# A change to a kernel

A Trainium2 kernel in Tile for eight cores. Each change is traced through the code before it is run; then its result is given, and at the end why.

## The reference

~~~python
import numpy as np
import jax
import jax.numpy as jnp
def _softmax(x, axis=-1):
    return jax.nn.softmax(x, axis=axis)
def _gelu(x):
    return jax.nn.gelu(x, approximate=True)
def _silu(x):
    return jax.nn.silu(x)
def _sigmoid(x):
    return jax.nn.sigmoid(x)
def _layernorm(x, axis=-1, eps=1e-05):
    m = jnp.mean(x, axis=axis, keepdims=True)
    v = jnp.var(x, axis=axis, keepdims=True)
    return (x - m) / jnp.sqrt(v + eps)
def _scatter_add(tgt, idx, src, axis=0):
    return tgt.at[idx].add(src)
def _segment_sum(src, seg, n):
    return jax.ops.segment_sum(src, seg, n)
kernel_name = 'mk_flamingo_gated_d1_seqx_r4_30e847'
def setup_float32(seed: int=0):
    np.random.seed(seed)
    _w = jnp.asarray
    def _rec_inputs():
        import jax
        import jax.numpy as jnp
        _rk = jax.random.key(0)
        x = -0.0002928 + 1 * jax.random.normal(jax.random.fold_in(_rk, 1), (4, 1024, 256), jnp.float32)
        _lenS = 1024 - jax.random.randint(jax.random.fold_in(_rk, 7), (4,), 0, max(1, 1024 // 4) + 1, jnp.int32)
        _lenS2 = 154 - jax.random.randint(jax.random.fold_in(_rk, 8), (4,), 0, max(1, 154 // 4) + 1, jnp.int32)
        _ctx_1024P = jax.random.normal(jax.random.fold_in(_rk, 11), (4, 16, 256), jnp.float32)
        _ctx_1024c = jax.random.dirichlet(jax.random.fold_in(_rk, 511), 0.3 * jnp.ones((16,), jnp.float32), (4, 154))
        _ctx_1024t = jnp.einsum('bsk,bkd->bsd', _ctx_1024c, _ctx_1024P)
        _ctx_1024t = _ctx_1024t * jax.lax.rsqrt(jnp.mean(jnp.square(_ctx_1024t)) + 1e-12) * 0.953939
        ctx_1024 = 2.81802e-05 + 1.00001 * (_ctx_1024t + 0.3 * jax.random.normal(jax.random.fold_in(_rk, 611), (4, 154, 256), jnp.float32))
        _g = jax.random.normal(jax.random.fold_in(_rk, 9001), (2, 1), jnp.float32)
        _g = jnp.sign(_g) * jnp.maximum(jnp.abs(_g), 1.0) + (_g == 0) * 1.0
        g_xattn = _g[0]
        g_ffn = _g[1]
        return (x, ctx_1024, g_xattn, g_ffn)
    x, ctx_1024, g_xattn, g_ffn = _rec_inputs()
    def _L0_xattn_setup():
        import jax, jax.numpy as jnp
        import numpy as np
        D_MODEL = 256
        N_HEADS = 16
        HEAD_DIM = D_MODEL // N_HEADS
        key = jax.random.key(0)
        k1, k2, k3, k4, k5, k6 = jax.random.split(key, 6)
        B, T_q, T_kv = (4, 256, 1024)
        s = 1.0 / np.sqrt(D_MODEL)
        return {'query': jax.random.normal(k1, (B, T_q, D_MODEL), dtype=jnp.float32), 'kv_source': jax.random.normal(k2, (B, T_kv, D_MODEL), dtype=jnp.float32), 'w_q': jax.random.normal(k3, (D_MODEL, D_MODEL), dtype=jnp.float32) * s, 'w_k': jax.random.normal(k4, (D_MODEL, D_MODEL), dtype=jnp.float32) * s, 'w_v': jax.random.normal(k5, (D_MODEL, D_MODEL), dtype=jnp.float32) * s, 'w_o': jax.random.normal(k6, (D_MODEL, D_MODEL), dtype=jnp.float32) * s}
    _L0_xattn_all = _L0_xattn_setup()
    _L0_xattn_in = {k: v for k, v in _L0_xattn_all.items() if k in ('w_q', 'w_k', 'w_v', 'w_o')}
    del _L0_xattn_all
    def _L0_ffn_setup():
        import jax, jax.numpy as jnp
        import numpy as np
        B, S, D, E = (2, 512, 256, 8)
        key = jax.random.key(0)
        ks = jax.random.split(key, 5)
        x = jax.random.normal(ks[0], (B, S, D), dtype=jnp.float32)
        router_w = jax.random.normal(ks[1], (E, D), dtype=jnp.float32) * 0.02
        router_b = jnp.zeros((E,), dtype=jnp.float32)
        expert_w = jax.random.normal(ks[2], (E, D, D), dtype=jnp.float32) * 0.02
        expert_b = jnp.zeros((E, D), dtype=jnp.float32)
        return {'x': x, 'router_w': router_w, 'router_b': router_b, 'expert_w': expert_w, 'expert_b': expert_b}
    _L0_ffn_all = _L0_ffn_setup()
    _L0_ffn_in = {k: v for k, v in _L0_ffn_all.items() if k in ('router_w', 'router_b', 'expert_w', 'expert_b')}
    del _L0_ffn_all
    return {'x': x, 'ctx_1024': ctx_1024, 'g_xattn': g_xattn, 'g_ffn': g_ffn, 'L0_xattn_w_q': _L0_xattn_in['w_q'], 'L0_xattn_w_k': _L0_xattn_in['w_k'], 'L0_xattn_w_v': _L0_xattn_in['w_v'], 'L0_xattn_w_o': _L0_xattn_in['w_o'], 'L0_ffn_router_w': _L0_ffn_in['router_w'], 'L0_ffn_router_b': _L0_ffn_in['router_b'], 'L0_ffn_expert_w': _L0_ffn_in['expert_w'], 'L0_ffn_expert_b': _L0_ffn_in['expert_b']}
def reference_float32(x, ctx_1024, g_xattn, g_ffn, L0_xattn_w_q, L0_xattn_w_k, L0_xattn_w_v, L0_xattn_w_o, L0_ffn_router_w, L0_ffn_router_b, L0_ffn_expert_w, L0_ffn_expert_b):
    import jax
    import jax.numpy as jnp
    def _L0_xattn_ref(query, kv_source, w_q, w_k, w_v, w_o):
        import jax, jax.numpy as jnp
        import numpy as np
        D_MODEL = 256
        N_HEADS = 16
        HEAD_DIM = D_MODEL // N_HEADS
        B, T_q, _ = query.shape
        T_kv = kv_source.shape[1]
        q = (query @ w_q.T).reshape(B, T_q, N_HEADS, HEAD_DIM)
        k = (kv_source @ w_k.T).reshape(B, T_kv, N_HEADS, HEAD_DIM)
        v = (kv_source @ w_v.T).reshape(B, T_kv, N_HEADS, HEAD_DIM)
        scale = HEAD_DIM ** (-0.5)
        attn = jax.nn.softmax(jnp.einsum('bqhd,bkhd->bhqk', q, k) * scale, axis=-1)
        out = jnp.einsum('bhqk,bkhd->bqhd', attn, v).reshape(B, T_q, D_MODEL)
        return out @ w_o.T
    def _L0_ffn_ref(x, router_w, router_b, expert_w, expert_b):
        import jax, jax.numpy as jnp
        import numpy as np
        B, S, D, E = (2, 512, 256, 8)
        logits = jnp.einsum('bsd,ed->bse', x, router_w) + router_b
        probs = jax.nn.softmax(logits, axis=-1)
        weights = jnp.max(probs, axis=-1)
        top1 = jnp.argmax(probs, axis=-1)
        y_all = jnp.einsum('bsd,eod->bseo', x, expert_w) + expert_b
        y = jnp.take_along_axis(y_all, top1[:, :, None, None], axis=2)[:, :, 0, :]
        out = y * weights[:, :, None]
        return out
    x = x + jnp.tanh(g_xattn[0]) * _L0_xattn_ref(_layernorm(x, axis=-1), ctx_1024, L0_xattn_w_q, L0_xattn_w_k, L0_xattn_w_v, L0_xattn_w_o)
    x = x + jnp.tanh(g_ffn[0]) * _L0_ffn_ref(_layernorm(x, axis=-1), L0_ffn_router_w, L0_ffn_router_b, L0_ffn_expert_w, L0_ffn_expert_b)
    return x
_drawn_inputs = setup_float32
def setup_float32(seed=0):
    import zlib
    import numpy as np
    out = dict(_drawn_inputs(seed))
    spreads = {'L0_ffn_router_b': (0.0, 0.28), 'L0_ffn_expert_b': (0.0, 0.449)}
    factors = {}
    for name, (base, spread) in spreads.items():
        noise = np.random.default_rng([zlib.crc32(name.encode()), seed]).standard_normal(out[name].shape)
        drawn = base * np.exp(spread * noise) if base else spread * noise
        out[name] = jnp.asarray(drawn.astype(out[name].dtype))
    for name, factor in factors.items():
        out[name] = (out[name] * factor).astype(out[name].dtype)
    return out
def setup_inputs():
    return {k: jnp.asarray(v).astype(jnp.bfloat16) for k, v in setup_float32(0).items()}
def reference(**inputs):
    out = reference_float32(**{k: v.astype(jnp.float32) for k, v in inputs.items()})
    return jax.tree.map(lambda v: v.astype(jnp.bfloat16), out)
~~~

## The kernel

This version passes the check below.

~~~python
import numpy as np
from concourse import mybir, replica_groups as rg
from concourse.libnrt import PhysicalAddress
from concourse.masks import make_identity
import concourse.bass as bass
ET = mybir.EngineType
A = mybir.AluOpType
AF = mybir.ActivationFunctionType
AX = mybir.AxisListType
GROUP = [list(range(8))]
BF = mybir.dt.bfloat16
F32 = mybir.dt.float32
LOW, HIGH = 1e18, 1e26
NT = 4
KV = 154
NR = KV - 128
EPS = 1e-5
STAG = 3.0
W = 0.1
def input_shard_spec():
    ab = ("core_a", "core_b")
    return {
        "x": (ab, "hbm", None),
        "ctx_1024": (ab, None, None),
        "L0_ffn_expert_w": (("core_a", "core_b", "hbm"), None, None),
        "L0_ffn_expert_b": (("core_a", "core_b", "hbm"), None),
    }
def _consts():
    p = np.arange(128)
    c = np.zeros((128, 40), np.float32)
    c[:, 0] = (p % 32 == 16) | (p % 32 == 17)
    c[:, 1] = -0.5
    c[:, 2] = EPS
    for j in range(4):
        c[:, 4 + j] = (p // 32 == j)
        c[:, 8 + j] = (p // NR == j)
    for e in range(8):
        c[:, 12 + e] = 2.0 ** (7 - e)
        c[:, 28 + e] = (-1.0) ** (e + 1)
    c[:, 20:24] = EPS
    c[:, 24:28] = -0.5
    return c
class Sched:
    def __init__(self, free, slots):
        self.ops, self.free, self.slots = {}, dict(free), dict(slots)
    def op(self, name, engs, deps=(), takes=None, holds=(), at=0.0, lat=None):
        self.ops[name] = dict(name=name, engs=engs, deps=[d for d in deps if d], takes=takes, holds=list(holds), at=at,
                              idx=len(self.ops), extra=lat or 0.0)
    @staticmethod
    def hop(a, b):
        if a == b:
            return {"PE": 0.0, "DVE": 0.06, "ACT": 0.04, "Pool": 0.1}.get(a, 0.0)
        return 0.2
    def plan(self, w=0.1, bias={}):
        ops = self.ops
        users = {n: [] for n in ops}
        for o in ops.values():
            for d in o["deps"]:
                users[d].append(o["name"])
        tail = {}
        def path(n):
            if n not in tail:
                o = ops[n]
                dur = min(v[0] for v in o["engs"].values()) + o["extra"]
                tail[n] = dur + max([path(u) + 0.15 for u in users[n]], default=0.0)
            return tail[n]
        for n in ops:
            path(n)
        tail = {n: v + bias.get(n, 0.0) for n, v in tail.items()}
        left = {n: sum(1 for u in ops.values() if n in u["holds"]) for n in ops}
        done, busy, order = {}, dict(self.free), []
        slots = {k: [(0.0, i) for i in range(v)] for k, v in self.slots.items()}
        self.slot = {}
        todo = list(ops)
        while todo:
            best = None
            for n in todo:
                o = ops[n]
                if any(d not in done for d in o["deps"]):
                    continue
                if o["takes"] and not slots[o["takes"]]:
                    continue
                ready = o["at"]
                if o["takes"]:
                    ready = max(ready, min(slots[o["takes"]])[0])
                for e, (dur, _) in o["engs"].items():
                    t = max(busy[e], ready)
                    for d in o["deps"]:
                        t = max(t, done[d][1] + self.hop(done[d][0], e) + ops[d]["extra"])
                    key = (t + (dur if len(o["engs"]) > 1 else min(v[0] for v in o["engs"].values())) * 0.5 - w * tail[n], o["idx"])
                    if best is None or key < best[0]:
                        best = (key, n, e, t, dur)
            assert best, sorted(todo)
            _, n, e, t, dur = best
            o = ops[n]
            todo.remove(n)
            busy[e] = t + dur
            done[n] = (e, t + dur)
            if o["takes"]:
                sl = min(slots[o["takes"]])
                self.slot[n] = sl[1]
                slots[o["takes"]].remove(sl)
            for h in o["holds"]:
                left[h] -= 1
                if left[h] == 0:
                    end = max(done[u][1] for u in ops if u in done and h in ops[u]["holds"]) + 0.2
                    slots[ops[h]["takes"]].append((end, self.slot[h]))
            order.append((t, len(order), n, e))
        self.trace = sorted(order)
        self.end = {n: done[n][1] for n in ops}
        return max(done[n][1] + ops[n]["extra"] for n in ops)
    def run(self):
        for t, _, n, e in self.trace:
            self.ops[n]["engs"][e][1]()
    def again(self, names):
        for n in names:
            next(iter(self.ops[n]["engs"].values()))[1]()
def kernel(tc, ins, outs):
    nc = tc.nc
    out = outs[0]
    x_d, ctx_d = ins["x"], ins["ctx_1024"]
    outv = out.rearrange("b s d -> (b s) d").rearrange("(r p t) d -> t p r d", r=8, p=128)
    V, S, G, T = nc.vector, nc.scalar, nc.gpsimd, nc.tensor
    with (
        tc.sbuf_pool(name="w", bufs=1) as wp,
        tc.psum_pool(name="psc", bufs=2) as psc,
        tc.psum_pool(name="pm", bufs=4) as pmp,
        tc.manual_schedule(engines={ET.PE, ET.Activation, ET.DVE, ET.SP, ET.Pool}),
    ):
        def mm(o, l, r, start=True, stop=True, **k):
            return T.matmul(o, l, r, start=start, stop=stop, **k)
        def sb(nm, shape, dt=BF):
            return wp.tile(shape, dt, name=nm)
        def big():
            return psc.tile([128, 2, 512], F32, name="sc")
        def misc(shape, dt=F32):
            return pmp.tile(shape, dt, name="ms")
        ident = sb("ident", [128, 128])
        make_identity(nc, ident[:])
        epsc = sb("epsc", [128, 2], F32)
        mhalf = sb("mhalf", [128, 2], F32)
        G.memset(epsc[:], EPS)
        G.memset(mhalf[:], -0.5)
        x_sb = sb("x_sb", [128, NT, 256])
        xv = x_d[0].rearrange("(p t) d -> p t d", p=128)
        ctx_sb = sb("ctx_sb", [77, 2, 256])
        wraw = {nm: sb(f"w{nm}_raw", [128, 2, 256]) for nm in "kqvo"}
        we_raw = sb("we_raw", [128, 2, 256])
        cst = sb("cst", [128, 40], F32)
        gg = sb("gg", [128, 2])
        rw_sb = sb("rw_sb", [8, 256])
        rb_b = sb("rb_b", [128, 8])
        eb_sb = sb("eb_sb", [128, 2])
        def wsrc(nm):
            return ins[f"L0_xattn_w_{nm}"].rearrange("(c p) d -> p c d", p=128)
        nc.sync.dma_start(out=x_sb[:, 0:2], in_=xv[:, 0:2])
        nc.sync.dma_start(out=ctx_sb[:], in_=ctx_d[0].rearrange("(p j) d -> p j d", j=2))
        nc.sync.dma_start(out=wraw["k"][:], in_=wsrc("k"))
        nc.sync.dma_start(out=wraw["q"][:], in_=wsrc("q"))
        nc.sync.dma_start(out=x_sb[:, 2:4], in_=xv[:, 2:4])
        nc.sync.dma_start(out=wraw["v"][:], in_=wsrc("v"))
        nc.sync.dma_start(out=wraw["o"][:], in_=wsrc("o"))
        nc.sync.dma_start(out=we_raw[:], in_=ins["L0_ffn_expert_w"][0].rearrange("(c p) d -> p c d", p=128))
        nc.sync.dma_start(out=rw_sb[:], in_=ins["L0_ffn_router_w"][:, :])
        nc.sync.dma_start(out=eb_sb[:], in_=ins["L0_ffn_expert_b"][0].rearrange("(c p) -> p c", p=128))
        cst_d = nc.inline_tensor(_consts(), name="cst_masks")
        G.dma_start(out=cst[:], in_=cst_d[:, :])
        G.dma_start(out=gg[:, 0:1], in_=ins["g_xattn"][:].unsqueeze(0).to_broadcast([128, 1]))
        G.dma_start(out=gg[:, 1:2], in_=ins["g_ffn"][:].unsqueeze(0).to_broadcast([128, 1]))
        G.dma_start(out=rb_b[:], in_=ins["L0_ffn_router_b"][:].unsqueeze(0).to_broadcast([128, 8]))
        wT = {nm: sb(f"w{nm}T", [128, 2, 512]) for nm in "qk"}
        wT["v"] = sb("wvT", [128, 2, 256])
        wT["o"] = sb("woT", [128, 2, 256])
        dum = sb("dum", [128, 512])
        V.memset(dum[:], 0.0)
        warm = sb("warm", [128, 1], F32)
        S.activation(warm[:], dum[:, 0:1], AF.Exp)
        V.memset(wT["k"][:], 0.0)
        V.memset(wT["q"][:], 0.0)
        ctxT = sb("ctxT", [128, 2, 128 + 4 * NR])
        vaug = sb("vaug", [128, 16, 17])
        vrem = sb("vrem", [4 * NR, 4, 4, 17])
        V.memset(vaug[:], 1.0)
        kp = sb("kp", [128, 4, KV])
        krem = sb("krem", [128, 4, 4, NR])
        qT = sb("qT", [128, NT, 4, 128])
        tg = sb("tg", [128, 2], F32)
        G_ = [sb(f"G{t}", [128, 20]) for t in range(NT)]
        for t in range(NT):
            V.memset(G_[t][:, 0:1], 0.0)
        rmR = cst[:, 4:8].unsqueeze(1).unsqueeze(3)
        rmB = cst[0:4 * NR, 8:12]
        def transposes(raw, o=None):
            pt = misc([128, 2, 256], BF)
            for dc in range(2):
                for oc in range(2):
                    T.transpose(pt[:, dc, 128 * oc:128 * oc + 128], raw[:, oc, 128 * dc:128 * dc + 128], ident[:])
            return pt
        def hpad(nm):
            return wT[nm][:].rearrange("p c (g w) -> p (c g) w", w=32)[:, :, 0:16]
        wz = misc([128, 512])
        for _ in range(5):
            mm(wz[:], dum[:, 0:128], dum[:])
        P = [sb(f"P{t}", [128, 20, 128]) for t in range(NT)]
        On = [sb(f"On{t}", [128, 16, 16]) for t in range(NT)]
        OT = [sb(f"OT{t}", [128, 2, 128]) for t in range(NT)]
        x1b = [sb(f"x1b{t}", [128, 256]) for t in range(NT)]
        x1T = [sb(f"x1T{t}", [128, 2, 128]) for t in range(NT)]
        xm = [sb(f"xm{t}", [128, 4, 2, 128]) for t in range(NT)]
        mB = [sb(f"mB{t}", [128, 5, 128]) for t in range(NT)]
        yy = [sb(f"y{t}", [128, 256], F32) for t in range(NT)]
        yz = [sb(f"yz{t}", [128, 256], F32) for t in range(NT)]
        sm = [sb(f"sm{t}", [128, 96], F32) for t in range(NT)]
        land = [sb(f"land{t}", [128, 8, 256]) for t in range(NT)]
        land2 = [sb(f"land2_{t}", [128, 8, 256]) for t in range(NT)]
        rcs = sb("rcs", [128, NT, 16], F32)
        clip = sb("clip", [128, NT, 16], F32)
        junk = sb("junk", [128, NT, 16], F32)
        bad = sb("bad", [128, 1], F32)
        bad8 = sb("bad8", [128, 8, 1], F32)
        bads = sb("bads", [128, 1], F32)
        ones1 = sb("ones1", [128, 1], F32)
        flag = sb("flag", [1, 1], mybir.dt.int32)
        V.memset(ones1[:], 1.0)
        mneg = sb("mneg", [128, 4, 128])
        mh = sb("mh", [128, 4, 4], F32)
        weT = sb("weT_all", [128, 8, 512])
        weT_own = sb("weT_own", [128, 2, 256])
        rwT = sb("rwT", [128, 2, 8])
        mv = sb("mv1", [128, NT, 2], F32)
        rstd1 = sb("rstd1", [128, NT], F32)
        ve1 = sb("ve1", [128, NT], F32)
        st1 = sb("st1", [128, NT, 6], F32)
        xn = [sb(f"xn{t}", [128, 256]) for t in range(NT)]
        xnT = [sb(f"xnT{t}", [128, 2, 128]) for t in range(NT)]
        wsum = sb("wsum", [128, 4], F32)
        V.memset(wsum[:], 0.0)
        wec = sb("wec", [128, 2, 256])
        rwc = sb("rwc", [8, 256])
        with tc.collective(replica_groups=GROUP, shared_outs=[weT[:], bad8[:]] + [l[:] for l in land + land2], sems=3 + NT) as cc:
            q = Sched({"PE": 2.4, "ACT": 1.5, "DVE": 2.1, "Pool": 3.0}, {"ms": 4, "sc": 2})
            H = {}
            def copy(dst, src, n, f32, scale=None):
                def act():
                    if scale is None:
                        S.copy(dst(), src())
                    else:
                        S.activation(dst(), src(), AF.Copy, scale=scale)
                def dve():
                    if scale is None:
                        V.tensor_copy(dst(), src())
                    else:
                        V.tensor_scalar(out=dst(), in0=src(), scalar1=scale, scalar2=None, op0=A.mult)
                return {"ACT": (0.05 + n / 1200, act), "DVE": (0.065 + n / (960 if f32 or scale is not None else 1920), dve)}
            def evac(name, src, dst, view, n, f32, deps=(), only=None, scale=None):
                e = copy(dst, view, n, f32, scale)
                if only:
                    e = {only: e[only]}
                q.op(name, e, [src, *deps], holds=[src])
            def p_ctr():
                H["ctr"] = pt = misc([128, 2, 2, 80], BF)
                for j in range(2):
                    for c in range(2):
                        T.transpose(pt[:, c, j, 0:77], ctx_sb[:, j, 128 * c:128 * c + 128], ident[:77, :77])
            q.op("ctr", {"PE": (0.35, p_ctr)}, takes="ms", at=2.7)
            evac("ctxT", "ctr", lambda: ctxT[:, :, 0:KV].rearrange("p c (j s) -> p c j s", j=2),
                 lambda: H["ctr"][:, :, :, 0:77], 308, False)
            def wtr(nm, raw, at, deps=()):
                def f():
                    H[nm + "tr"] = transposes(raw)
                q.op(nm + "tr", {"PE": (0.4, f)}, deps, takes="ms", at=at)
            wtr("k", wraw["k"], 3.1)
            wtr("q", wraw["q"], 3.5)
            wtr("v", wraw["v"], 4.4)
            wtr("o", wraw["o"], 4.8)
            for nm in "kq":
                evac(f"w{nm}T", nm + "tr", lambda nm=nm: hpad(nm),
                     lambda nm=nm: H[nm + "tr"][:].rearrange("p c (g w) -> p (c g) w", w=16), 512, False)
            evac("wvT", "vtr", lambda: wT["v"][:], lambda: H["vtr"][:], 512, False)
            q.op("tg", {"ACT": (0.1, lambda: S.activation(tg[:], gg[:], AF.Tanh))}, at=5.2)
            evac("woT", "otr", lambda: wT["o"][:], lambda: H["otr"][:], 512, False, deps=["tg"], scale=tg[:, 0:1])
            def p_kmm():
                H["kmm"] = kps = big()
                for c in range(4):
                    for dc in range(2):
                        mm(kps[:, c // 2, 256 * (c % 2):256 * (c % 2) + KV], wT["k"][:, dc, 128 * c:128 * c + 128],
                           ctxT[:, dc, 0:KV], start=dc == 0, stop=dc == 1)
            q.op("kmm", {"PE": (0.7, p_kmm)}, ["wkT", "ctxT"], takes="sc")
            q.op("kp", {"ACT": (0.66, lambda: S.activation(
                kp[:], H["kmm"][:].rearrange("p b (c k) -> p (b c) k", c=2)[:, :, 0:KV], AF.Identity, bias=cst[:, 0:1]))},
                ["kmm"], holds=["kmm"])
            def p_crep():
                for j in range(1, 4):
                    G.tensor_copy(ctxT[:, :, 128 + NR * j:128 + NR * j + NR], ctxT[:, :, 128:KV])
            q.op("crep", {"Pool": (0.5, p_crep)}, ["ctxT"])
            q.op("krem", {"Pool": (0.84, lambda: G.tensor_tensor(
                out=krem[:], in0=kp[:, :, 128:KV].unsqueeze(2).to_broadcast([128, 4, 4, NR]),
                in1=rmR.to_broadcast([128, 4, 4, NR]), op=A.mult))}, ["kp"])
            q.op("vrem1", {"Pool": (0.14, lambda: G.tensor_copy(
                vrem[:, :, :, 16], rmB.unsqueeze(1).to_broadcast([4 * NR, 4, 4])))}, at=4.0)
            def p_vmm():
                H["vmm"] = vps = misc([128, 256])
                for dc in range(2):
                    mm(vps[:], ctxT[:, dc, 0:128], wT["v"][:, dc, :], start=dc == 0, stop=dc == 1)
            def p_rmm():
                H["rmm"] = vrp = misc([4 * NR, 256])
                for dc in range(2):
                    mm(vrp[:], ctxT[:, dc, 128:128 + 4 * NR], wT["v"][:, dc, :], start=dc == 0, stop=dc == 1)
            q.op("vmm", {"PE": (0.3, p_vmm)}, ["wvT", "ctxT"], takes="ms")
            evac("vaug", "vmm", lambda: vaug[:, :, 0:16], lambda: H["vmm"][:].rearrange("p (h d) -> p h d", h=16), 256, True)
            q.op("rmm", {"PE": (0.3, p_rmm)}, ["wvT", "crep"], takes="ms")
            q.op("vrem", {"DVE": (0.335, lambda: V.tensor_tensor(
                out=vrem[:, :, :, 0:16], in0=H["rmm"][:].rearrange("p (u j d) -> p u j d", u=4, j=4),
                in1=rmB.unsqueeze(1).unsqueeze(3).to_broadcast([4 * NR, 4, 4, 16]), op=A.mult))}, ["rmm"], holds=["rmm"])
            def p_wsum():
                V.reduce_sum(out=wsum[:, 0:2], in_=we_raw[:], axis=AX.X)
            wj = sb("wj", [128, 256])
            def a_wsum():
                for o in range(2):
                    S.activation(wj[:], we_raw[:, o], AF.Copy, accum_out=wsum[:, o:o + 1])
            q.op("wsum", {"DVE": (0.6, p_wsum), "ACT": (0.85, a_wsum)}, at=5.3)
            q.op("wsum2", {"DVE": (0.33, lambda: V.reduce_sum(out=wsum[0:8, 2:3], in_=rw_sb[:], axis=AX.X)),
                           "ACT": (0.42, lambda: S.activation(wj[0:8], rw_sb[:], AF.Copy, accum_out=wsum[0:8, 2:3]))}, at=5.4)
            q.op("wsum3", {"DVE": (0.07, lambda: V.tensor_scalar(
                out=wsum[:, 0:3], in0=wsum[:, 0:3], scalar1=1.0 / 256, scalar2=None, op0=A.mult))}, ["wsum", "wsum2"])
            q.op("wsum4", {"DVE": (0.07, lambda: V.scalar_tensor_tensor(
                out=wsum[:, 0:2], in0=eb_sb[:], scalar=-1.0 / 256, in1=wsum[:, 0:2], op0=A.mult, op1=A.add))}, ["wsum3"])
            q.op("wec", {"Pool": (1.0, lambda: G.tensor_tensor(
                out=wec[:], in0=we_raw[:], in1=wsum[:, 0:2].unsqueeze(2).to_broadcast([128, 2, 256]), op=A.subtract))}, ["wsum4"])
            q.op("rwc", {"Pool": (0.57, lambda: G.tensor_tensor(
                out=rwc[:], in0=rw_sb[:], in1=wsum[0:8, 2:3].to_broadcast([8, 256]), op=A.subtract))}, ["wsum3"])
            wtr("e", wec, 0.0, ["wec"])
            evac("weT", "etr", lambda: weT_own[:], lambda: H["etr"][:], 512, False)
            inc = []
            def p_bc():
                inc.append(cc.remote_dma_broadcast_einops(weT[:], weT_own[:].rearrange("p c o -> p (c o)"),
                                                          remote_sem=cc.sems[0], repeat="R p f -> S p R f"))
            q.op("bc", {"Pool": (0.1, p_bc)}, ["weT"], lat=3.5)
            q.op("bcw", {"Pool": (0.05, lambda: cc.wait_inc(cc.sems[0], inc[0], acquire=[weT[:]]))}, ["bc"])
            def p_rtr():
                H["rtr"] = pt = misc([128, 2, 8], BF)
                for dc in range(2):
                    T.transpose(pt[:, dc, :], rwc[:, 128 * dc:128 * dc + 128], ident[:8, :8])
            q.op("rtr", {"PE": (0.1, p_rtr)}, ["rwc"], takes="ms")
            evac("rwT", "rtr", lambda: rwT[:], lambda: H["rtr"][:], 16, False)
            for t in range(NT):
                q.op(f"st{t}", {"DVE": (0.335, lambda t=t: V.bn_stats(st1[:, t], x_sb[:, t, :]))}, at=2.4 if t < 2 else 4.0)
                q.op(f"ag{t}", {"DVE": (0.08, lambda t=t: V.bn_aggr(mv[:, t, :], st1[:, t]))}, [f"st{t}"])
            def p_rs(a, n):
                s_ = slice(a, a + n)
                G.tensor_tensor(out=ve1[:, s_], in0=mv[:, s_, 1], in1=epsc[:, 0:n], op=A.add)
                G.tensor_tensor(out=rstd1[:, s_], in0=ve1[:, s_], in1=mhalf[:, 0:n], op=A.pow)
            q.op("rs0", {"Pool": (0.75, lambda: p_rs(0, 1))}, ["ag0"])
            q.op("rs1", {"Pool": (0.75, lambda: p_rs(1, 1))}, ["ag1"])
            q.op("rs2", {"Pool": (0.9, lambda: p_rs(2, 2))}, ["ag2", "ag3"])
            for t in range(NT):
                def p_xn(t, e):
                    e.tensor_scalar(out=xn[t][:], in0=x_sb[:, t, :], scalar1=mv[:, t, 0:1], scalar2=rstd1[:, t:t + 1],
                                    op0=A.subtract, op1=A.mult)
                q.op(f"xn{t}", {"DVE": (0.256, lambda t=t: p_xn(t, V)), "Pool": (1.19, lambda t=t: p_xn(t, G))},
                     [f"rs{min(t, 2)}"])
                def p_xtr(t=t):
                    H[f"xtr{t}"] = pt = misc([128, 2, 128], BF)
                    for dc in range(2):
                        T.transpose(pt[:, dc, :], xn[t][:, 128 * dc:128 * dc + 128], ident[:])
                q.op(f"xtr{t}", {"PE": (0.2, p_xtr)}, [f"xn{t}"], takes="ms")
                evac(f"xnT{t}", f"xtr{t}", lambda t=t: xnT[t][:], lambda t=t: H[f"xtr{t}"][:], 256, False)
                def p_q(t=t):
                    H[f"q{t}"] = qp = misc([128, 4, 128])
                    for c in range(4):
                        for dc in range(2):
                            mm(qp[:, c, :], wT["q"][:, dc, 128 * c:128 * c + 128], xnT[t][:, dc, :], start=dc == 0, stop=dc == 1)
                q.op(f"q{t}", {"PE": (0.55, p_q)}, [f"xnT{t}", "wqT"], takes="ms")
                evac(f"qT{t}", f"q{t}", lambda t=t: qT[:, t], lambda t=t: H[f"q{t}"][:], 512, True)
            def p_s(t, i):
                H[f"s{t}{i}"] = sc = big()
                scv = sc[:].rearrange("p b (u n) -> p b u n", u=4)
                for c in range(4):
                    if i < 2:
                        for b in range(2):
                            r = 2 * i + b
                            mm(scv[:, b, c, :], kp[32 * r:32 * r + 32, c, 0:128], qT[32 * r:32 * r + 32, t, c, :])
                    else:
                        mm(scv[0:4 * NR, 0, c, :], krem[:, c], qT[:, t, c, :])
            def p_e(t, i):
                sc = H[f"s{t}{i}"]
                if i < 2:
                    S.activation(P[t][:, 8 * i:8 * i + 8, :], sc[:].rearrange("p b (u n) -> p (b u) n", u=4), AF.Exp, scale=0.25)
                else:
                    S.activation(P[t][0:4 * NR, 16:20, :], sc[0:4 * NR, 0].rearrange("p (u n) -> p u n", u=4), AF.Exp, scale=0.25)
            def p_pv(t):
                H[f"pv{t}"] = O = misc([128, 16, 17])
                k = 0
                for r in range(4):
                    for c in range(4):
                        mm(O[:, 4 * c + r, :], P[t][:, 4 * r + c, :], vaug[:, 4 * c + r, :], start=k == 0, stop=False,
                           skip_group_check=True)
                        k += 1
                for c in range(4):
                    mm(O[:, 4 * c:4 * c + 4, :], P[t][0:4 * NR, 16 + c, :], vrem[:, c], start=False, stop=c == 3,
                       skip_group_check=True)
            def p_otr(t):
                H[f"ot{t}"] = pt = misc([128, 2, 128], BF)
                Onf = On[t][:].rearrange("p h d -> p (h d)")
                for dc in range(2):
                    T.transpose(pt[:, dc, :], Onf[:, 128 * dc:128 * dc + 128], ident[:])
            def p_wo(t):
                H[f"x1{t}"] = xp = misc([128, 256])
                mm(xp[:], ident[:], x_sb[:, t, :], start=True, stop=False)
                for dc in range(2):
                    mm(xp[:], OT[t][:, dc, :], wT["o"][:, dc, :], start=False, stop=dc == 1)
            def p_tx(t):
                H[f"tx{t}"] = pt = misc([128, 2, 128], BF)
                for dc in range(2):
                    T.transpose(pt[:, dc, :], x1b[t][:, 128 * dc:128 * dc + 128], ident[:])
            def p_lr(t):
                H[f"lr{t}"] = lp = misc([128, 8])
                for dc in range(2):
                    mm(lp[:], x1T[t][:, dc, :], rwT[:, dc, :], start=dc == 0, stop=dc == 1)
            def p_mask(t):
                H[f"mp{t}"] = mp = misc([128, 5, 128], BF)
                for j in range(5):
                    T.transpose(mp[:, j, :], G_[t][:, 12 + j:13 + j].to_broadcast([128, 128]), ident[:])
            def p_z(t, j):
                if j == 0:
                    H[f"z{t}"] = misc([128, 2, 256])
                Z = H[f"z{t}"]
                for dc in range(2):
                    mm(Z[:], xm[t][:, j, dc, :], weT[:, 2 * j:2 * j + 2, 256 * dc:256 * dc + 256],
                       start=(j == 0 and dc == 0), stop=(j == 3 and dc == 1))
            row = []
            for t in range(NT):
                first = len(q.ops)
                m = sm[t]
                D = cst[:, 12:20]
                def p_rstd(m=m):
                    G.tensor_tensor(out=m[:, 24:25], in0=m[:, 23:24], in1=epsc[:, 0:1], op=A.add)
                    G.tensor_tensor(out=m[:, 25:26], in0=m[:, 24:25], in1=mhalf[:, 0:1], op=A.pow)
                def p_std(t=t, m=m):
                    G.tensor_tensor(out=m[:, 26:27], in0=m[:, 24:25], in1=m[:, 25:26], op=A.mult)
                    G.tensor_tensor(out=G_[t][:, 16:17], in0=m[:, 26:27], in1=m[:, 22:23], op=A.subtract)
                    G.tensor_tensor(out=m[:, 27:28], in0=m[:, 25:26], in1=tg[:, 1:2], op=A.mult)
                def p_sel(m=m):
                    G.tensor_tensor(out=m[:, 32:33], in0=m[:, 27:28], in1=m[:, 36:37], op=A.mult)
                    G.tensor_tensor(out=m[:, 34:35], in0=m[:, 32:33], in1=m[:, 33:34], op=A.mult)
                    G.tensor_tensor(out=m[:, 35:36], in0=m[:, 32:33], in1=m[:, 34:35], op=A.subtract)
                for i in range(3):
                    q.op(f"s{t}{i}", {"PE": (0.3, lambda t=t, i=i: p_s(t, i))}, [f"qT{t}", "kp" if i < 2 else "krem"], takes="sc")
                    q.op(f"e{t}{i}", {"ACT": ((0.904, 0.904, 0.478)[i], lambda t=t, i=i: p_e(t, i))}, [f"s{t}{i}"], holds=[f"s{t}{i}"])
                q.op(f"pv{t}", {"PE": (0.62, lambda t=t: p_pv(t))}, [f"e{t}{i}" for i in range(3)] + ["vaug", "vrem", "vrem1"], takes="ms")
                q.op(f"rc{t}", {"DVE": (0.165, lambda t=t, m=m: V.reciprocal(rcs[:, t], H[f"pv{t}"][:, :, 16]))}, [f"pv{t}"], holds=[f"pv{t}"])
                q.op(f"on{t}", {"DVE": (0.335, lambda t=t, m=m: V.tensor_tensor(
                    out=On[t][:], in0=H[f"pv{t}"][:, :, 0:16], in1=rcs[:, t].unsqueeze(2).to_broadcast([128, 16, 16]),
                    op=A.mult))}, [f"rc{t}"], holds=[f"pv{t}"])
                q.op(f"ot{t}", {"PE": (0.2, lambda t=t: p_otr(t))}, [f"on{t}"], takes="ms")
                evac(f"OT{t}", f"ot{t}", lambda t=t: OT[t][:], lambda t=t: H[f"ot{t}"][:], 256, False)
                q.op(f"x1{t}", {"PE": (0.42, lambda t=t: p_wo(t))}, [f"OT{t}", "woT"], takes="ms")
                evac(f"x1b{t}", f"x1{t}", lambda t=t: x1b[t][:], lambda t=t: H[f"x1{t}"][:], 256, True, only="ACT")
                q.op(f"bn{t}", {"DVE": (0.335, lambda t=t, m=m: V.bn_stats(m[:, 16:22], x1b[t][:]))}, [f"x1b{t}"])
                q.op(f"ba{t}", {"DVE": (0.08, lambda m=m: V.bn_aggr(m[:, 22:24], m[:, 16:22]))}, [f"bn{t}"])
                q.op(f"rstd{t}", {"Pool": (0.75, p_rstd)}, [f"ba{t}"])
                q.op(f"std{t}", {"Pool": (0.45, p_std)}, [f"rstd{t}", "tg"])
                q.op(f"tx{t}", {"PE": (0.2, lambda t=t: p_tx(t))}, [f"x1b{t}"], takes="ms")
                evac(f"x1T{t}", f"tx{t}", lambda t=t: x1T[t][:], lambda t=t: H[f"tx{t}"][:], 256, False)
                q.op(f"lr{t}", {"PE": (0.06, lambda t=t: p_lr(t))}, [f"x1T{t}", "rwT"], takes="ms")
                q.op(f"lg{t}", {"DVE": (0.14, lambda t=t, m=m: V.scalar_tensor_tensor(
                    out=m[:, 40:48], in0=H[f"lr{t}"][:], scalar=m[:, 25:26], in1=rb_b[:], op0=A.mult, op1=A.add))},
                    [f"lr{t}", f"rstd{t}"], holds=[f"lr{t}"])
                q.op(f"mx{t}", {"DVE": (0.08, lambda m=m: V.reduce_max(out=m[:, 28:29], in_=m[:, 40:48], axis=AX.X))}, [f"lg{t}"])
                q.op(f"s8{t}", {"DVE": (0.14, lambda m=m, D=D: V.scalar_tensor_tensor(
                    out=m[:, 48:56], in0=m[:, 40:48], scalar=m[:, 28:29], in1=D, op0=A.is_equal, op1=A.mult,
                    accum_out=m[:, 29:30]))}, [f"mx{t}"])
                q.op(f"G{t}", {"DVE": (0.13, lambda t=t, m=m, D=D: V.tensor_scalar(
                    out=G_[t][:, 1:9], in0=D, scalar1=m[:, 29:30], scalar2=None, op0=A.is_le))}, [f"s8{t}"])
                q.op(f"o4{t}", {"DVE": (0.08, lambda t=t: V.tensor_tensor(
                    out=G_[t][:, 12:16], in0=G_[t][:, 2:10:2], in1=G_[t][:, 0:8:2], op=A.subtract))}, [f"G{t}"])
                q.op(f"b1{t}", {"DVE": (0.14, lambda m=m, D=D: V.scalar_tensor_tensor(
                    out=m[:, 72:80], in0=D, scalar=m[:, 29:30], in1=cst[:, 28:36], op0=A.is_le, op1=A.mult,
                    accum_out=m[:, 33:34]))}, [f"s8{t}"])
                q.op(f"dd{t}", {"Pool": (0.15, lambda m=m: G.tensor_tensor(
                    out=m[:, 56:64], in0=m[:, 40:48], in1=m[:, 28:29].to_broadcast([128, 8]), op=A.subtract))}, [f"mx{t}"])
                q.op(f"ex{t}", {"ACT": (0.2, lambda m=m: S.activation(
                    m[:, 64:72], m[:, 56:64], AF.Exp, accum_out=m[:, 31:32]))}, [f"dd{t}"])
                q.op(f"rp{t}", {"DVE": (0.075, lambda m=m: V.reciprocal(m[:, 36:37], m[:, 31:32]))}, [f"ex{t}"])
                q.op(f"sel{t}", {"Pool": (0.5, p_sel)}, [f"rp{t}", f"b1{t}", f"std{t}"])
                q.op(f"mp{t}", {"PE": (0.35, lambda t=t: p_mask(t))}, [f"o4{t}", f"std{t}"], takes="ms")
                evac(f"mB{t}", f"mp{t}", lambda t=t: mB[t][:], lambda t=t: H[f"mp{t}"][:], 640, False)
                q.op(f"xc{t}", {"DVE": (0.2, lambda t=t: V.tensor_tensor(
                    out=x1T[t][:], in0=x1T[t][:], in1=mB[t][:, 4:5, :].to_broadcast([128, 2, 128]), op=A.add))},
                    [f"mB{t}", f"x1T{t}", f"lr{t}"])
                q.op(f"xm{t}", {"DVE": (0.6, lambda t=t: V.tensor_tensor(
                    out=xm[t][:], in0=x1T[t][:].unsqueeze(1).to_broadcast([128, 4, 2, 128]),
                    in1=mB[t][:, 0:4].unsqueeze(2).to_broadcast([128, 4, 2, 128]), op=A.mult))}, [f"xc{t}"])
                for j in range(4):
                    q.op(f"z{t}" if j == 0 else f"z{t}_{j}", {"PE": (0.53, lambda t=t, j=j: p_z(t, j))},
                         [f"xm{t}", "bcw"] if j == 0 else [f"z{t}" if j == 1 else f"z{t}_{j - 1}"],
                         takes="ms" if j == 0 else None)
                fin = dict(lat=4.0 + STAG * (NT - 1 - t))
                if t < NT - 1:
                    q.op(f"y{t}", {"ACT": (0.264, lambda t=t, m=m: S.activation(
                        yy[t][:], H[f"z{t}"][:, 0, :], AF.Copy, scale=m[:, 35:36]))}, [f"z{t}_3", f"sel{t}"], holds=[f"z{t}"])
                    q.op(f"y1{t}", {"DVE": (0.4, lambda t=t, m=m: V.scalar_tensor_tensor(
                        out=yz[t][:], in0=H[f"z{t}"][:, 1, :], scalar=m[:, 34:35], in1=x1b[t][:], op0=A.mult, op1=A.add))},
                        [f"y{t}"], holds=[f"z{t}"])
                    q.op(f"o{t}", {"Pool": (0.6, lambda t=t: G.tensor_tensor(
                        out=land[t][:, 0, :], in0=yz[t][:], in1=yy[t][:], op=A.add))}, [f"y1{t}"], **fin)
                else:
                    q.op(f"y{t}", {"DVE": (0.4, lambda t=t, m=m: V.scalar_tensor_tensor(
                        out=yy[t][:], in0=H[f"z{t}"][:, 0, :], scalar=m[:, 35:36], in1=x1b[t][:], op0=A.mult, op1=A.add))},
                        [f"z{t}_3", f"sel{t}"], holds=[f"z{t}"])
                    q.op(f"o{t}", {"DVE": (0.4, lambda t=t, m=m: V.scalar_tensor_tensor(
                        out=land[t][:, 0, :], in0=H[f"z{t}"][:, 1, :], scalar=m[:, 34:35], in1=yy[t][:], op0=A.mult,
                        op1=A.add))}, [f"y{t}"], holds=[f"z{t}"], **fin)
                row.append(list(q.ops)[first:])
            def p_bad():
                V.tensor_scalar(out=clip[:], in0=rcs[:], scalar1=1.0 / HIGH, scalar2=1.0 / LOW, op0=A.max, op1=A.min)
                V.scalar_tensor_tensor(out=junk[:], in0=clip[:], scalar=1.0, in1=rcs[:], op0=A.mult, op1=A.not_equal,
                                       accum_out=bad[:])
            q.op("bad", {"DVE": (0.32, p_bad)}, [f"rc{t}" for t in range(NT)])
            q.op("badx", {"Pool": (0.1, lambda: inc.append(cc.remote_dma_broadcast_einops(
                bad8[:], bad[:], remote_sem=cc.sems[1 + NT], repeat="R p f -> S p R f")))}, ["bad", "bcw"])
            q.plan(W)
            q.run()
            for arm in tc.SwitchCoreId([ET.Pool, ET.SP], n=128):
                r = arm.logical % 8
                phys0 = rg.logical_to_physical_core_id(arm.logical - r, 0)
                dst = PhysicalAddress.from_phys(phys0)
                if r != 0:
                    mask_ = rg.get_dma_mask_from_physical(int(arm), phys0)
                    for t in range(NT):
                        cc.remote_dma(land[t][:, r, :], land[t][:, 0, :], remote_sem=cc.sems[1 + t], pid=dst.pnc,
                                      routing_id=dst.rid, dma_engine_mask=mask_)
                else:
                    cc.wait_entry_barrier(synchronizes=[])
                    tot = 0
                    for j in range(1, 8):
                        ph = rg.logical_to_physical_core_id(arm.logical + j, 0)
                        tot += bin(rg.get_dma_mask_from_physical(ph, phys0)).count("1")
                    for t in range(NT):
                        cc.wait_inc(cc.sems[1 + t], tot, acquire=[land[t][:]])
                        nc.sync.dma_start(out=outv[t], in_=land[t][:])
            cc.wait_inc(cc.sems[1 + NT], inc[1], acquire=[bad8[:]])
            V.reduce_sum(out=bads[:], in_=bad8[:, :, 0], axis=AX.X)
            tot_ps = misc([1, 1])
            mm(tot_ps[:], bads[:], ones1[:])
            V.tensor_scalar(out=bads[0:1, :], in0=tot_ps[:], scalar1=0.5, scalar2=None, op0=A.is_ge)
            V.tensor_copy(flag[:], bads[0:1, :])
            redo = nc.values_load(flag[0:1, 0:1], min_val=0, max_val=1,
                                  skip_runtime_bounds_check_because="result of a comparison, 0 or 1")
            with tc.If(redo > 0):
                V.memset(mneg[:], 0.0)
                for t in range(NT):
                    for r0 in (0, 2):
                        for c0, n in ((0, 3), (3, 1)):
                            sc = big()
                            for b in range(2):
                                r = r0 + b
                                for c in range(n):
                                    mm(sc[:, b, KV * c:KV * c + KV], qT[32 * r:32 * r + 32, t, c0 + c, :],
                                       kp[32 * r:32 * r + 32, c0 + c, :])
                            for b in range(2):
                                V.reduce_max(out=mh[:, c0:c0 + n, r0 + b],
                                             in_=sc[:, b, 0:KV * n].rearrange("p (u n) -> p u n", u=n), axis=AX.X)
                    V.tensor_scalar(out=mneg[:, :, 16:128:32], in0=mh[:], scalar1=-1.0, scalar2=None, op0=A.mult)
                    V.scalar_tensor_tensor(out=mneg[:, :, 17:128:32], in0=mh[:], scalar=-1.0, in1=mneg[:, :, 16:128:32],
                                           op0=A.mult, op1=A.subtract)
                    pt = misc([128, 4, 128], BF)
                    for c in range(4):
                        T.transpose(pt[:, c, :], mneg[:, c, :], ident[:])
                    V.tensor_tensor(out=qT[:, t], in0=qT[:, t], in1=pt[:], op=A.add)
                    q.again(row[t])
                inc2 = sum(cc.remote_dma_broadcast_einops(land2[t][:], land[t][:, 0, :], remote_sem=cc.sems[2 + NT],
                                                          repeat="R p f -> S p R f") for t in range(NT))
                cc.wait_inc(cc.sems[2 + NT], inc2, acquire=[l[:] for l in land2])
                for t in range(NT):
                    nc.sync.dma_start(out=outv[t], in_=land2[t][:])
~~~

## The check

Each version is built for the chip and then run in the instruction-level simulator with its race detector on. The run must end, and the outputs must be finite and agree with the reference within bounds. A version can fail by a data race, a semaphore race, a deadlock, NaN or inf, wrong values, a read of memory that it has not written, or a refusal by the build. The simulator fills memory that was never written with NaN and refuses most reads of bytes that still belong to an earlier tile. Tile gives a tile its slot at its first write; tiles of one tag take their slots in the order in which the code first writes them, while other ready work may be reordered; a deadlock over slots is found when the kernel is built.

## Change 1, to the kernel above

~~~diff
--- before.py
+++ after.py
@@ -10,7 +10,7 @@
 GROUP = [list(range(8))]
 BF = mybir.dt.bfloat16
 F32 = mybir.dt.float32
-LOW, HIGH = 1e18, 1e26
+LIMIT = 72.0
 NT = 4
 KV = 154
 NR = KV - 128
@@ -214,8 +214,14 @@
         land = [sb(f"land{t}", [128, 8, 256]) for t in range(NT)]
         land2 = [sb(f"land2_{t}", [128, 8, 256]) for t in range(NT)]
         rcs = sb("rcs", [128, NT, 16], F32)
-        clip = sb("clip", [128, NT, 16], F32)
-        junk = sb("junk", [128, NT, 16], F32)
+        bm = sb("bm", [128, 4])
+        gab = sb("gab", [128, 4, 128])
+        rbo = sb("rbo", [128, 4, 4])
+        kk = sb("kk", [128, 4, 128])
+        kkr = sb("kkr", [128, 4, 4, NR])
+        umx = sb("umx", [128, 2], F32)
+        gsc = [sb(f"gsc{j}", [128, 1], F32) for j in range(2)]
+        V.memset(umx[:], 0.0)
         bad = sb("bad", [128, 1], F32)
         bad8 = sb("bad8", [128, 8, 1], F32)
         bads = sb("bads", [128, 1], F32)
@@ -289,6 +295,47 @@
             q.op("kp", {"ACT": (0.66, lambda: S.activation(
                 kp[:], H["kmm"][:].rearrange("p b (c k) -> p (b c) k", c=2)[:, :, 0:KV], AF.Identity, bias=cst[:, 0:1]))},
                 ["kmm"], holds=["kmm"])
+            def p_gram():
+                H["gram"] = gp = misc([128, 4, 128])
+                for c in range(4):
+                    for dc in range(2):
+                        w = wT["q"][:, dc, 128 * c:128 * c + 128]
+                        mm(gp[:, c, :], w, w, start=dc == 0, stop=dc == 1)
+            q.op("bm", {"Pool": (0.1, lambda: G.tensor_copy(bm[:], cst[:, 4:8]))}, at=3.5)
+            q.op("gram", {"PE": (0.55, p_gram)}, ["wqT"], takes="ms")
+            q.op("gab", {"ACT": (0.47, lambda: S.activation(gab[:], H["gram"][:], AF.Abs))}, ["gram"], holds=["gram"])
+            def p_gsum():
+                H["gsum"] = gp = misc([128, 4, 4])
+                for c in range(4):
+                    mm(gp[:, c, :], gab[:, c, :], bm[:])
+            q.op("gsum", {"PE": (0.27, p_gsum)}, ["gab", "bm"], takes="ms")
+            q.op("rbo", {"DVE": (0.09, lambda: V.tensor_tensor(
+                out=rbo[:], in0=H["gsum"][:], in1=cst[:, 4:8].unsqueeze(1).to_broadcast([128, 4, 4]), op=A.mult))},
+                ["gsum"], holds=["gsum"])
+            q.op("kk", {"Pool": (0.72, lambda: G.tensor_tensor(out=kk[:], in0=kp[:, :, 0:128], in1=kp[:, :, 0:128], op=A.mult)),
+                        "ACT": (0.48, lambda: S.activation(kk[:], kp[:, :, 0:128], AF.Square)),
+                        "DVE": (0.33, lambda: V.tensor_tensor(out=kk[:], in0=kp[:, :, 0:128], in1=kp[:, :, 0:128], op=A.mult))},
+                 ["kp"])
+            def p_kkr(e):
+                b = kp[:, :, 128:KV].unsqueeze(2).to_broadcast([128, 4, 4, NR])
+                e.tensor_tensor(out=kkr[:], in0=b, in1=b, op=A.mult)
+            q.op("kkr", {"Pool": (0.6, lambda: p_kkr(G)), "DVE": (0.28, lambda: p_kkr(V))}, ["kp"])
+            def p_um(j):
+                H[f"um{j}"] = um = misc([128, 16])
+                for c in range(4):
+                    if j == 0:
+                        mm(um[:, 4 * c:4 * c + 4], kk[:, c, :], rbo[:, c, :])
+                    else:
+                        mm(um[0:4 * NR, 4 * c:4 * c + 4], kkr[:, c].rearrange("p j k -> p (j k)"), rbo[:, c, :])
+            def p_gsc(j, n):
+                V.reduce_max(out=umx[0:n, j:j + 1], in_=H[f"um{j}"][0:n, :], axis=AX.X)
+                V.tensor_scalar(out=gsc[j][:], in0=umx[:, j:j + 1], scalar1=(LIMIT / 4) ** 2, scalar2=0.25, op0=A.is_le,
+                                op1=A.mult)
+            for j, nm, n in ((0, "kk", 128), (1, "kkr", 4 * NR)):
+                q.op(f"um{j}", {"PE": (0.27, lambda j=j: p_um(j))}, [nm, "rbo"], takes="ms")
+                q.op(f"gsc{j}", {"DVE": (0.16, lambda j=j, n=n: p_gsc(j, n))}, [f"um{j}"], holds=[f"um{j}"])
+            q.op("bad", {"DVE": (0.07, lambda: V.tensor_tensor(out=bad[:], in0=gsc[0][:], in1=gsc[1][:], op=A.add))},
+                 ["gsc0", "gsc1"])
             def p_crep():
                 for j in range(1, 4):
                     G.tensor_copy(ctxT[:, :, 128 + NR * j:128 + NR * j + NR], ctxT[:, :, 128:KV])
@@ -385,9 +432,10 @@
             def p_e(t, i):
                 sc = H[f"s{t}{i}"]
                 if i < 2:
-                    S.activation(P[t][:, 8 * i:8 * i + 8, :], sc[:].rearrange("p b (u n) -> p (b u) n", u=4), AF.Exp, scale=0.25)
+                    S.activation(P[t][:, 8 * i:8 * i + 8, :], sc[:].rearrange("p b (u n) -> p (b u) n", u=4), AF.Exp, scale=gsc[0][:])
                 else:
-                    S.activation(P[t][0:4 * NR, 16:20, :], sc[0:4 * NR, 0].rearrange("p (u n) -> p u n", u=4), AF.Exp, scale=0.25)
+                    S.activation(P[t][0:4 * NR, 16:20, :], sc[0:4 * NR, 0].rearrange("p (u n) -> p u n", u=4), AF.Exp,
+                                 scale=gsc[1][0:4 * NR])
             def p_pv(t):
                 H[f"pv{t}"] = O = misc([128, 16, 17])
                 k = 0
@@ -446,7 +494,7 @@
                     G.tensor_tensor(out=m[:, 35:36], in0=m[:, 32:33], in1=m[:, 34:35], op=A.subtract)
                 for i in range(3):
                     q.op(f"s{t}{i}", {"PE": (0.3, lambda t=t, i=i: p_s(t, i))}, [f"qT{t}", "kp" if i < 2 else "krem"], takes="sc")
-                    q.op(f"e{t}{i}", {"ACT": ((0.904, 0.904, 0.478)[i], lambda t=t, i=i: p_e(t, i))}, [f"s{t}{i}"], holds=[f"s{t}{i}"])
+                    q.op(f"e{t}{i}", {"ACT": ((0.904, 0.904, 0.478)[i], lambda t=t, i=i: p_e(t, i))}, [f"s{t}{i}", f"gsc{i // 2}"], holds=[f"s{t}{i}"])
                 q.op(f"pv{t}", {"PE": (0.62, lambda t=t: p_pv(t))}, [f"e{t}{i}" for i in range(3)] + ["vaug", "vrem", "vrem1"], takes="ms")
                 q.op(f"rc{t}", {"DVE": (0.165, lambda t=t, m=m: V.reciprocal(rcs[:, t], H[f"pv{t}"][:, :, 16]))}, [f"pv{t}"], holds=[f"pv{t}"])
                 q.op(f"on{t}", {"DVE": (0.335, lambda t=t, m=m: V.tensor_tensor(
@@ -512,13 +560,8 @@
                         out=land[t][:, 0, :], in0=H[f"z{t}"][:, 1, :], scalar=m[:, 34:35], in1=yy[t][:], op0=A.mult,
                         op1=A.add))}, [f"y{t}"], holds=[f"z{t}"], **fin)
                 row.append(list(q.ops)[first:])
-            def p_bad():
-                V.tensor_scalar(out=clip[:], in0=rcs[:], scalar1=1.0 / HIGH, scalar2=1.0 / LOW, op0=A.max, op1=A.min)
-                V.scalar_tensor_tensor(out=junk[:], in0=clip[:], scalar=1.0, in1=rcs[:], op0=A.mult, op1=A.not_equal,
-                                       accum_out=bad[:])
-            q.op("bad", {"DVE": (0.32, p_bad)}, [f"rc{t}" for t in range(NT)])
             q.op("badx", {"Pool": (0.1, lambda: inc.append(cc.remote_dma_broadcast_einops(
-                bad8[:], bad[:], remote_sem=cc.sems[1 + NT], repeat="R p f -> S p R f")))}, ["bad", "bcw"])
+                bad8[:], bad[:], remote_sem=cc.sems[1 + NT], repeat="R p f -> S p R f")))}, ["bad"])
             q.plan(W)
             q.run()
             for arm in tc.SwitchCoreId([ET.Pool, ET.SP], n=128):
@@ -543,12 +586,14 @@
             V.reduce_sum(out=bads[:], in_=bad8[:, :, 0], axis=AX.X)
             tot_ps = misc([1, 1])
             mm(tot_ps[:], bads[:], ones1[:])
-            V.tensor_scalar(out=bads[0:1, :], in0=tot_ps[:], scalar1=0.5, scalar2=None, op0=A.is_ge)
+            V.tensor_scalar(out=bads[0:1, :], in0=tot_ps[:], scalar1=8 * 128 * 0.5 - 0.125, scalar2=None, op0=A.is_le)
             V.tensor_copy(flag[:], bads[0:1, :])
             redo = nc.values_load(flag[0:1, 0:1], min_val=0, max_val=1,
                                   skip_runtime_bounds_check_because="result of a comparison, 0 or 1")
             with tc.If(redo > 0):
                 V.memset(mneg[:], 0.0)
+                for j in range(2):
+                    V.memset(gsc[j][:], 0.25)
                 for t in range(NT):
                     for r0 in (0, 2):
                         for c0, n in ((0, 3), (3, 1)):
~~~

### Trace

1. The diff, hunk by hunk.
- `LOW, HIGH` become `LIMIT = 72.0`.
- `clip` and `junk` go. `bm`, `gab`, `rbo`, `kk`, `kkr`, `umx`, `gsc[0..1]` arrive, with a memset of `umx`.
- New ops on tag `ms`: `gram`, `gsum`, `um0`, `um1`. Without PSUM slots: `bm`, `gab`, `rbo`, `kk`, `kkr`, `gsc0`, `gsc1`, `bad`.
- `p_e` takes its scale from `gsc[0][:]` or `gsc[1][0:4 * NR]`, and ops `e{t}{i}` gain the dep `gsc{i // 2}`.
- The old `p_bad` over `rcs` goes. `badx` loses its dep on `bcw`.
- The flag test becomes `is_le` against `8 * 128 * 0.5 - 0.125`. The redo block memsets both `gsc` to 0.25.

2. Removed names. `LOW`, `HIGH`, `clip` and `junk` were read only in `p_bad`, which is also gone. `rcs` keeps its writer `rc{t}` and reader `on{t}`. Each `row[t]` is cut from `first = len(q.ops)`, and the new ops precede the loop over t, so no row contains them.

3. Gram operands. Is all of `wT["q"]` written before `gram`? `V.memset(wT["q"][:], 0.0)` covers everything and `wqT` fills 16 of each 32 columns; `gram` depends on `wqT`. Its output, [128, 4, 128] F32, is 2048 bytes, one bank. At c=0, dc=0 start clears the bank's bits and overwrites; dc=1 adds over columns 0-127. At c=1 start clears bits again, but c=0 is finished and, as the Trainium skill's PSUM page states, only bits are cleared, not data. The last trip, c=3, fills columns 384-511. No group is open when another starts.

4. Abs and block sums. `gab` is an ACT read of PSUM into SBUF, all 512 columns. `gsum` for c writes columns 4c..4c+3 of a [128, 16] output with lhsT [128,128] and rhs `bm[:]` [128,4], both BF. `bm` is a Pool copy of SBUF `cst[:, 4:8]`, listed as a dep. `rbo` has one PSUM input, one SBUF input, and an SBUF output of matching shape [128,4,4].

5. Squares. `kk` and `kkr` read `kp`, which ACT writes for all 128 partitions and KV=154 columns. Pool alternatives touch SBUF only. `kkr` is [128,4,4,26]; `kkr[:, c].rearrange(...)` gives 104 adjacent columns. `um1` then writes rows 0-103, and `p_gsc(1, 104)` reads rows 0-103 only.

6. Are rows 104-127 of `umx[:, 1]` ever unwritten? `V.memset(umx[:], 0.0)` fills them, so `gsc[1]` becomes (0 <= 324) * 0.25 = 0.25 there. The reduce then the `tensor_scalar` are consecutive DVE instructions with a read after write; Tile tracks it by access and generates the semaphore. `manual_schedule` fixes order while the kernel writes no semaphores for local work elsewhere either.

7. Does the bound measure the right thing? `rbo[i,c,j]` is the row sum of |Gram| inside head block j, kept only where i lies in block j. `um` sums k_i² times it, an upper bound of |W^T k|². The layernormed row has norm at most 16, so the scaled score is at most 4·sqrt(um), and um <= 324 gives 72. The constant rows 16 and 17 of `kp` contribute 1 times a zero gram row. Typical k_i² near 1 and row sums near 2 give um around 30, far under 324; scale is 0.25 as before. exp(72) times 154 also stays finite.

8. `scale=gsc[1][0:4 * NR]` is [104,1] F32 against an input of 104 partitions; ScalarE takes a per-partition pointer scale. `e{t}2` depends on `gsc1`, the others on `gsc0`.

9. Can PSUM slots lock up? `s00` and `s01` may hold both `sc` slots until `gsc0`. The chain to `gsc0` is `gram`, `gab`, `gsum`, `rbo`, `um0`: it needs only `ms`. Every `ms` holder among these is drained by ACT or DVE without a further `ms` slot: gram by gab, gsum by rbo, um by gsc. `lr` waits for `rstd`, which needs no slot, and `z` waits for `sel`, whose chain passed `lr` already. The planner's own times give an executable order on each engine, since a taker starts after the last holder's end, and emission is sorted by those times. No cycle.

10. `badx` without `bcw`: does `inc[1]` still belong to it? `inc` is appended in run order. By rough times, `bad` may be ready near 7.3 and `bc` near 8.8, so inversion looks possible. The planner's key is t plus half the duration minus 0.1·tail. The tail of `bc` includes lat 3.5, the z chain and lat 13 on `o0`, about 20, so its key is near 6.8; its ancestors have longer tails still. `badx` has key near 7.4 with almost no tail. Thus `bc` is expected to be planned first, Pool's busy time passes it, and `badx` lands after it and likely before `bcw` (key near 10.7). This is an estimate, not an exact plan. Were the two swapped, the counts would matter only if two 128-partition broadcasts to the same ranks return different values; the builder's lines for that are not printed.

11. Semaphores and remote data. `badx` increments `sems[1 + NT]`, `bc` `sems[0]`: distinct, so two transfers in flight do not share a count. `bad8` is in `shared_outs`, has no other writer, and is read after `wait_inc(..., acquire=[bad8[:]])`. Source `bad` is not rewritten. With `bcw` gone as a dep, nothing in `badx` read what `bcw` acquired.

12. Flag arithmetic. All good: 0.25+0.25=0.5 per partition, eight ranks give 4.0, 128 rows give 512 > 511.875, flag 0. One failing half gives 511.75, flag 1. These are exact in F32. On redo, DVE memsets `gsc` to 0.25 before `q.again(row[t])`; the write follows ACT's earlier reads under Tile's tracking.

13. Names and space. The loop `for j, nm, n` rebinds kernel locals, but lambdas bind `j=j, n=n`, and `wtr` and `evac` use parameters. New SBUF is about 3 KiB per partition against 512 bytes freed; the tiles sum far below 208 KiB.

14. Forecast: the riskiest access is the final wait using `inc[1]`, closed by the priority of `bc` over `badx`, with the partial `umx` column closed by its memset. No fault is certain; the expected result is a pass with the redo branch untaken.

Verdict before the run: it passes the check (chance of passing: 85 in 100).

### Result

The version passed the check.

## Why change 1 passed

A near version produced NaN or inf:

~~~text
concourse.bass_interp.WorkerFailure: Worker process crashed during simulation: 1 (exit code 1), 2 (exit code 1), 3 (exit code 1), 4 (exit code 1), 5 (exit code 1), 6 (exit code 1), 7 (exit code 1), 8 (exit code 1)
Worker 1 raised bass_rust.NonfiniteError: dt.float32@sc_341_set:[[1024, 128], [1, 1024]]_acted has 131072 nonfinite elements, 100%
(The other workers' errors are in this exception's `raised`, and on stderr.)
~~~

From that version to this one (the hunks that bear on the fault; 4 others are left out):

~~~diff
--- before.py
+++ after.py
@@ -142,7 +142,4 @@
         G.memset(epsc[:], EPS)
         G.memset(mhalf[:], -0.5)
-        b100=sb("b100",[128,1],F32); G.memset(b100[:],100.0)
-        b0=sb("b0",[128,1],F32); G.memset(b0[:],0.0)
-        HB=[b100]
         x_sb = sb("x_sb", [128, NT, 256])
         xv = x_d[0].rearrange("(p t) d -> p t d", p=128)
@@ -293,4 +296,45 @@
                 kp[:], H["kmm"][:].rearrange("p b (c k) -> p (b c) k", c=2)[:, :, 0:KV], AF.Identity, bias=cst[:, 0:1]))},
                 ["kmm"], holds=["kmm"])
+            def p_gram():
+                H["gram"] = gp = misc([128, 4, 128])
+                for c in range(4):
+                    for dc in range(2):
+                        w = wT["q"][:, dc, 128 * c:128 * c + 128]
+                        mm(gp[:, c, :], w, w, start=dc == 0, stop=dc == 1)
+            q.op("bm", {"Pool": (0.1, lambda: G.tensor_copy(bm[:], cst[:, 4:8]))}, at=3.5)
+            q.op("gram", {"PE": (0.55, p_gram)}, ["wqT"], takes="ms")
+            q.op("gab", {"ACT": (0.47, lambda: S.activation(gab[:], H["gram"][:], AF.Abs))}, ["gram"], holds=["gram"])
+            def p_gsum():
+                H["gsum"] = gp = misc([128, 4, 4])
+                for c in range(4):
+                    mm(gp[:, c, :], gab[:, c, :], bm[:])
+            q.op("gsum", {"PE": (0.27, p_gsum)}, ["gab", "bm"], takes="ms")
+            q.op("rbo", {"DVE": (0.09, lambda: V.tensor_tensor(
+                out=rbo[:], in0=H["gsum"][:], in1=cst[:, 4:8].unsqueeze(1).to_broadcast([128, 4, 4]), op=A.mult))},
+                ["gsum"], holds=["gsum"])
+            q.op("kk", {"Pool": (0.72, lambda: G.tensor_tensor(out=kk[:], in0=kp[:, :, 0:128], in1=kp[:, :, 0:128], op=A.mult)),
+                        "ACT": (0.48, lambda: S.activation(kk[:], kp[:, :, 0:128], AF.Square)),
+                        "DVE": (0.33, lambda: V.tensor_tensor(out=kk[:], in0=kp[:, :, 0:128], in1=kp[:, :, 0:128], op=A.mult))},
+                 ["kp"])
+            def p_kkr(e):
+                b = kp[:, :, 128:KV].unsqueeze(2).to_broadcast([128, 4, 4, NR])
+                e.tensor_tensor(out=kkr[:], in0=b, in1=b, op=A.mult)
+            q.op("kkr", {"Pool": (0.6, lambda: p_kkr(G)), "DVE": (0.28, lambda: p_kkr(V))}, ["kp"])
+            def p_um(j):
+                H[f"um{j}"] = um = misc([128, 16])
+                for c in range(4):
+                    if j == 0:
+                        mm(um[:, 4 * c:4 * c + 4], kk[:, c, :], rbo[:, c, :])
+                    else:
+                        mm(um[0:4 * NR, 4 * c:4 * c + 4], kkr[:, c].rearrange("p j k -> p (j k)"), rbo[:, c, :])
+            def p_gsc(j, n):
+                V.reduce_max(out=umx[0:n, j:j + 1], in_=H[f"um{j}"][0:n, :], axis=AX.X)
+                V.tensor_scalar(out=gsc[j][:], in0=umx[:, j:j + 1], scalar1=(LIMIT / 4) ** 2, scalar2=0.25, op0=A.is_le,
+                                op1=A.mult)
+            for j, nm, n in ((0, "kk", 128), (1, "kkr", 4 * NR)):
+                q.op(f"um{j}", {"PE": (0.27, lambda j=j: p_um(j))}, [nm, "rbo"], takes="ms")
+                q.op(f"gsc{j}", {"DVE": (0.16, lambda j=j, n=n: p_gsc(j, n))}, [f"um{j}"], holds=[f"um{j}"])
+            q.op("bad", {"DVE": (0.07, lambda: V.tensor_tensor(out=bad[:], in0=gsc[0][:], in1=gsc[1][:], op=A.add))},
+                 ["gsc0", "gsc1"])
             def p_crep():
                 for j in range(1, 4):
@@ -387,10 +431,10 @@
                         mm(scv[0:4 * NR, 0, c, :], krem[:, c], qT[:, t, c, :])
             def p_e(t, i):
-                hb=HB
                 sc = H[f"s{t}{i}"]
                 if i < 2:
-                    S.activation(P[t][:, 8 * i:8 * i + 8, :], sc[:].rearrange("p b (u n) -> p (b u) n", u=4), AF.Exp, scale=0.25, bias=hb[0][0:sc.shape[0]] if i<2 else hb[0][0:4*NR])
+                    S.activation(P[t][:, 8 * i:8 * i + 8, :], sc[:].rearrange("p b (u n) -> p (b u) n", u=4), AF.Exp, scale=gsc[0][:])
                 else:
-                    S.activation(P[t][0:4 * NR, 16:20, :], sc[0:4 * NR, 0].rearrange("p (u n) -> p u n", u=4), AF.Exp, scale=0.25, bias=hb[0][0:sc.shape[0]] if i<2 else hb[0][0:4*NR])
+                    S.activation(P[t][0:4 * NR, 16:20, :], sc[0:4 * NR, 0].rearrange("p (u n) -> p u n", u=4), AF.Exp,
+                                 scale=gsc[1][0:4 * NR])
             def p_pv(t):
                 H[f"pv{t}"] = O = misc([128, 16, 17])
@@ -451,5 +495,5 @@
                 for i in range(3):
                     q.op(f"s{t}{i}", {"PE": (0.3, lambda t=t, i=i: p_s(t, i))}, [f"qT{t}", "kp" if i < 2 else "krem"], takes="sc")
-                    q.op(f"e{t}{i}", {"ACT": ((0.904, 0.904, 0.478)[i], lambda t=t, i=i: p_e(t, i))}, [f"s{t}{i}"], holds=[f"s{t}{i}"])
+                    q.op(f"e{t}{i}", {"ACT": ((0.904, 0.904, 0.478)[i], lambda t=t, i=i: p_e(t, i))}, [f"s{t}{i}", f"gsc{i // 2}"], holds=[f"s{t}{i}"])
                 q.op(f"pv{t}", {"PE": (0.62, lambda t=t: p_pv(t))}, [f"e{t}{i}" for i in range(3)] + ["vaug", "vrem", "vrem1"], takes="ms")
                 q.op(f"rc{t}", {"DVE": (0.165, lambda t=t, m=m: V.reciprocal(rcs[:, t], H[f"pv{t}"][:, :, 16]))}, [f"pv{t}"], holds=[f"pv{t}"])
~~~

The place most likely to break was the exponent in `p_e`. It now has no bias, and its scale is `gsc[j]`. The line `scalar1=(LIMIT / 4) ** 2, scalar2=0.25, op0=A.is_le, op1=A.mult` makes that scale 0.25 where the bound `um` is at most 324, and 0 elsewhere. A layernormed row has norm at most 16, so an admitted scaled score is at most 0.25·16·18 = 72, up to rounding. exp(72) is about 1.9e31, and 154 such terms sum to about 2.9e33, inside fp32. A rejected partition gives exp(0) = 1, and `bad` drops for the flag. The dep `gsc{i // 2}` puts the scale before its reader.

The near version kept scale 0.25 but added `bias=hb[0]`, with `HB=[b100]` memset to 100. fp32 overflows above about exp(88.7), so every scaled score above about -11.3 becomes infinite. The message fits: an `sc` tile after activation has 131072 = 128·1024 nonfinite elements, 100%. Its shape points to `e{t}0` or `e{t}1`; which t is not named. A later check of `rcs` cannot undo an infinity already raised. The deciding rule is fp32 range, tied to the code by the message. Nothing printed shows whether any partition took the scale 0.

On a chip. No chip run of this version is shown, and a pass in the simulator leaves that open.

The trace in hindsight. Step 7 decided it: its limit of 72 keeps the exponential finite, though it leaves out that a failing bound sets the scale to 0. Step 9 is literally false in "`lr` waits for `rstd`" and "`z` waits for `sel`": `lr{t}` depends on `x1T{t}` and `rwT`, while `lg{t}` needs `rstd{t}`; `z{t}` depends on `xm{t}` and `bcw`, while `y{t}` needs `sel{t}`. It also says that the chain to `gsc0` needs only `ms`, but `um0` needs `kk`, `kk` needs `kp`, and `kp` needs `kmm`, which takes an `sc` slot; since `s00` itself waits for `kp`, that slot is drained before `s00` and `s01` can hold both. The slot conclusion stands. Step 10 rested on estimated plan times and on unprinted builder lines; a push adds 2 per sender, doubled for a Shared destination, and `weT` and `bad8` are both SBUF tiles of `wp`, so swapped counts would be equal. The pass settles the slot doubt for this build. Steps 5, 12 and 13 recount correctly: 104 columns, 511.75 against 511.875, 2936 bytes added.

To carry over. When an overflow check after an exponential is replaced by a bound before it, check that the admitted exponent, bias included, stays below about 88.7 and low enough that the sum of the terms stays finite too, that a rejected case gets an exponent that also stays below this, and that the scale is a dependency of the activation.
